# A change to a kernel

A Trainium2 kernel in raw Bass. Each change is traced through the code before it is run; then its result is given, and at the end why.

## The inputs

The reference program's inputs, by name, type and shape:

~~~text
x: float32 [8, 256, 256]
ctx_1024: float32 [8, 256, 256]
mask_1x1xSxS2_ik0: int32 [1, 1, 256, 256]
L0_attn_Wq: float32 [256, 256]
L0_attn_bq: float32 [256]
L0_attn_Wk: float32 [256, 256]
L0_attn_bk: float32 [256]
L0_attn_Wv: float32 [256, 256]
L0_attn_bv: float32 [256]
L0_attn_Wo: float32 [256, 256]
L0_attn_bo: float32 [256]
L0_xattn_Wv: float32 [256, 256]
L0_xattn_bv: float32 [256]
L0_xattn_Wk: float32 [256, 256]
L0_xattn_bk: float32 [256]
L0_xattn_Wq: float32 [256, 256]
L0_xattn_bq: float32 [256]
L0_xattn_Wo: float32 [256, 256]
L0_xattn_bo: float32 [256]
L0_ffn_Wg: float32 [256, 8]
L0_ffn_W1: float32 [8, 256, 1024]
L0_ffn_b1: float32 [8, 1024]
L0_ffn_W2: float32 [8, 1024, 256]
L0_ffn_b2: float32 [8, 256]
~~~

## The kernel

This version passes the check below. Parts that the changes do not touch are left out, as marked.

~~~python
from contextlib import ExitStack
from functools import partial
import concourse.bass as bass
from concourse import mybir
F32 = mybir.dt.float32
F32R = mybir.dt.float32r
BF16 = mybir.dt.bfloat16
I32 = mybir.dt.int32
U32 = mybir.dt.uint32
ALU = mybir.AluOpType
ACT = mybir.ActivationFunctionType
AX = mybir.AxisListType
P = 128
NB = 8
S = 256
# ... lines 16 to 18 left out
HD = D // H
NE = 8
# ... lines 21 to 43 left out
class Step:
    def __init__(self, j, u):
        self.j, self.u = j, u
        self.v = 2 * j + u
        self.p = u
    def back(self, k):
        n = self.u - k
        return Step(self.j + n // 2, n % 2)
    def inside(self, count):
        return not isinstance(self.v, int) or 0 <= self.v < count
LAST_BATCH = Step((NB - 1) // 2, (NB - 1) % 2)
def pipeline(eng, count, lag, body, first):
    for n in range(first):
        body(Step(n // 2, n % 2))
    pairs = (count - first) // 2
    with eng.Fori(first // 2, first // 2 + pairs) as j:
        for u in range(2):
            body(Step(j, u))
    for n in range(first + 2 * pairs, count + lag):
        body(Step(n // 2, n % 2))
def wait_count(eng, sem, count, apart):
    if apart is not None and not isinstance(count, int):
# ... lines 66 to 70 left out
class Event:
# ... lines 72 to 75 left out
    def wait(self, eng, step, k=None, apart=None):
        if isinstance(step.v, int) and step.v < 0:
            return
        n = self.per if k is None else k + 1
        wait_count(eng, self.sem, step.j * (2 * self.per * self.unit) + (step.u * self.per + n) * self.unit, apart)
class ParityDma:
# ... lines 82 to 85 left out
    def wait(self, eng, step, apart=None):
        if isinstance(step.v, int) and step.v < 0:
            return
        wait_count(eng, self.sems[step.p], step.j * (16 * self.per) + 16 * self.per, apart)
class RowsIn:
    def __init__(self, sems):
        self.sems = sems
    def at(self, inst, step):
        early = isinstance(step.v, int) and 2 <= step.v < 4
        inst.then_inc(self.sems[step.v if early else step.p], 16)
    def wait(self, eng, step, apart=None):
        if isinstance(step.v, int) and step.v < 4:
            if step.v >= 0:
                eng.wait_ge(self.sems[step.v], 16)
            return
        wait_count(eng, self.sems[step.p], step.j * 16, apart)
# ... lines 102 to 104 left out
class Core:
    def __init__(self, nc, t, out, ctx):
        self.nc, self.t, self.out, self.ctx = nc, t, out, ctx
        self.e, self.m, self.hi, self.lo = {}, {}, {}, {}
# ... lines 109 to 114 left out
def event(core, name, per=1):
    return Event(sem(core, name), per)
def dma_event(core, name, per=1):
    return ParityDma([sem(core, f"{name}{i}") for i in range(2)], per)
def run(core):
    nc, t = core.nc, core.t
    core.psum = [core.ctx.enter_context(nc.psum_tensor(f"bank{i}", [P, 512], F32)) for i in range(8)]
    top = nc.sbuf_usable_end
    core.base = (nc.sbuf_base + 63) // 64 * 64
    core.cursor = core.base
    core.top = top
# ... lines 126 to 135 left out
    for name, (engine, setup, finish) in programs.items():
        @engine
        def _(eng, name=name, setup=setup, finish=finish):
            core.apart = (eng.alloc_register(f"{name}_count"), core.E["x_first0"])
            setup(core, eng)
            for n in range(-1, NB + 2):
                attention(core, name, eng, Step(n // 2, n % 2))
            pipeline(eng, MAX_TILES, MOE_LAG, lambda it: experts(core, name, eng, it), first=UNROLLED)
            finish(core, eng)
def buffer(core, name, free, dt=F32, parts=P):
# ... lines 146 to 164 left out
    core.cursor = place(NE - 3)
    plan_even_stacks(core)
    assert core.cursor <= place(NE - EARLY)
    core.cursor = places
    plan_odd_stacks(core)
    assert core.cursor <= place(NE - 3)
    core.cursor = zone
    plan_late_experts(core, late_end)
    assert core.cursor <= places
    core.cursor = places
    core.experts_w = buffer(core, "experts_w", [NE * PLACE], F32R)
def plan_shared(core):
    sb = partial(buffer, core)
    core.ident = sb("ident", [P])
    core.ones = sb("ones", [P])
    core.x2_at = core.cursor
    core.x2 = sb("x2", [TT, D])
    core.logits = sb("logits", [TT, NE])
    core.gate_w = sb("gate_w", [KT, NE])
    core.top8 = sb("top8", [TT, 8])
    core.idx8 = sb("idx8", [TT, 8], U32)
    core.tile_expert = sb("tile_expert", [MAX_TILES + 1], I32)
    core.tile_splits = sb("tile_splits", [MAX_TILES + 1], I32)
    core.tile_col = sb("tile_col", [MAX_TILES + 1], I32)
    core.stats = sb("stats", [3, KT, 6])
    core.moments = sb("moments", [3, KT, 2])
    core.rstd = sb("rstd", [3, KT])
    core.minus_half = sb("minus_half", [KT])
    core.neg_ksq = sb("neg_ksq", [KT])
    core.r_den = sb("r_den", [KT])
    core.bias_col = {k: sb("bias_" + "_".join(k), [KT])
                     for k in (("attn", "bq"), ("attn", "bk"), ("attn", "bv"), ("xattn", "bq"), ("xattn", "bk"))}
def plan_late(core):
    sb = partial(buffer, core)
    core.w = {}
    core.tr_hi, core.tr_lo = [None] * 3, [None] * 3
    core.tr_hi[2], core.tr_lo[2] = sb("tr_hi2", [KT, S], F32R), sb("tr_lo2", [KT, S], F32R)
    core.w["xattn", "Wo"] = (sb("xattnWoh", [KT, D], F32R), sb("xattnWol", [KT, D], F32R))
    core.xn_ffn = sb("xn_ffn", [KT, D])
    core.xf_t = sb("xf_t", [KT, S])
def plan_early(core):
    sb = partial(buffer, core)
    core.neg_half = sb("neg_half", [P], F32R)
    for i in range(2):
        core.tr_hi[i], core.tr_lo[i] = sb(f"tr_hi{i}", [KT, S], F32R), sb(f"tr_lo{i}", [KT, S], F32R)
    for n in ("q", "p"):
        core.hi[n], core.lo[n] = sb(n + "_hi", [KT, S], F32R), sb(n + "_lo", [KT, S], F32R)
    core.hi["v"], core.lo["v"] = sb("v_hi", [KT, VCOLS], F32R), sb("v_lo", [KT, VCOLS], F32R)
# ... lines 213 to 215 left out
    core.bias_row = {k: sb("bias_" + "_".join(k), [D])
                     for k in (("attn", "bo"), ("xattn", "bv"), ("xattn", "bo"))}
def plan_even_stacks(core):
    sb = partial(buffer, core)
    core.q_stack, core.k_stack, core.v_aug = ([sb(f"{n}0", shape, dt), None] for n, shape, dt in (
        ("q_stack", [KT, H // KT, S], F32R), ("k_stack", [H // KT, S], F32R), ("v_aug", [KT, H, 32], F32)))
    core.hi["k"], core.lo["k"] = sb("k_hi", [KT, S], F32R), sb("k_lo", [KT, S], F32R)
def plan_odd_stacks(core):
    sb = partial(buffer, core)
    core.q_stack[1] = sb("q_stack1", [KT, H // KT, S], F32R)
    core.k_stack[1] = sb("k_stack1", [H // KT, S], F32R)
    core.v_aug[1] = sb("v_aug1", [KT, H, 32])
    core.exp_ring = sb("exp_ring", [8, 2, S])
    core.heads_t = sb("heads_t", [4, S])
    core.heads = sb("heads", [KT, D])
    core.value_bias = core.heads[:, 0, :].rearrange("p (m n) -> p m n", m=KT)
    core.ident_bf = sb("ident_bf", [P], BF16)
    core.mask_q = sb("mask_q", [KT, S], BF16)
    core.mask_k = sb("mask_k", [KT, S], BF16)
    core.max_hi = sb("max_hi", [S], F32R)
    core.max_lo = sb("max_lo", [S], F32R)
    core.one_rows = core.max_hi[0:1, :]
    core.row_max = sb("row_max", [KT, H])
    core.r_heads = sb("r_heads", [KT, H])
    for n in ("cq", "ck"):
        core.hi[n], core.lo[n] = sb(n + "_hi", [KT, S], F32R), sb(n + "_lo", [KT, S], F32R)
    core.ctx_in = sb("ctx_in", [KT, D])
    core.xn = sb("xn", [KT, D])
    core.xn_cross = sb("xn_cross", [KT, D])
    core.x1 = sb("x1", [KT, D])
    core.full = sb("full", [KT, S])
    core.mask_int = core.full[:, :, :].bitcast(I32)
    core.q_sq, core.k_sq = sb("q_sq", [KT, S]), sb("k_sq", [KT, S])
    core.prob = sb("prob", [KT, S])
    end, core.cursor = core.cursor, core.cursor - 3 * KT * S * 4 + S * 4
    core.norm_hi = sb("norm_hi", [S], F32R)
    core.cursor += S * 4
    core.norm_lo = sb("norm_lo", [S], F32R)
    core.cursor = end
def plan_late_experts(core, late_end):
    sb = partial(buffer, core)
    core.hid_hi = [sb(f"hid_hi{i}", [FT, P], F32R) for i in range(2)]
    core.y = [sb(f"y{i}", [D]) for i in range(2)]
    start = core.cursor
    row_hot, tile_vals = sb("row_hot", [count(1), P], F32R), sb("tile_vals", [count(1), 3, *col_shape(1)], F32R)
    end, core.cursor = core.cursor, start
    core.filler = sb("filler", [2, NE // 2, P])
    assert core.cursor <= end
    core.cursor = start + KT * S * 4
    assert core.cursor == late_end
    core.b1_rows = sb("b1_rows", [P])
# ... lines 267 to 269 left out
    core.cursor = end
    core.b1_cols = sb("b1_cols", [NE * FT])
    core.b2_row = sb("b2_row", [NE * D])
    core.slots_in = [sb(f"slots_in{i}", [D]) for i in range(2)] + more
    core.slots_t = [sb(f"slots_t{i}", [KT, P]) for i in range(2)]
    core.b1_tile = [sb(f"b1_tile{i}", [FT]) for i in range(2)]
    core.gather_now = [sb(f"gather_now{i}", [1], U32) for i in range(2)] + more_now
    core.scatter_now = [sb(f"scatter_now{i}", [1], U32) for i in range(2)]
    core.iota_f = sb("iota_f", [P])
    core.iota_p = sb("iota_p", [TT], I32)
    core.token_f = sb("token_f", [TT])
    core.strict = sb("strict", [P])
    core.choice = sb("choice", [TT, 2])
    core.onehot = sb("onehot", [2, TT, NE])
    core.both = sb("both", [TT, NE])
    start = core.cursor
    core.totals = sb("totals", [TT, NE])
    core.within = sb("within", [TT, NE])
    core.running = [sb(f"running{i}", [TT, NE]) for i in range(2)]
    end, core.cursor = core.cursor, start
    core.cmp_tiles = sb("cmp_tiles", [LAST, NE - 1])
    core.jumps = sb("jumps", [LAST, NE - 1])
    assert core.cursor <= end
    core.cursor = start
    core.tmp = sb("tmp", [3, COLS[1] + 1])
    assert core.cursor <= end
    core.cursor = start
    core.iota_i = sb("iota_i", [P], I32)
    core.cursor = end
    core.rank = sb("rank", [TT, NE])
    core.picked = sb("picked", [2, TT, NE])
    core.slot = sb("slot", [2, TT])
    core.slot_int, core.tile_int, core.row_int = (sb(n, [2, TT], I32) for n in ("slot_int", "tile_int", "row_int"))
    core.slot_tile = sb("slot_tile", [2, TT])
    core.slot_row = sb("slot_row", [2, TT])
    core.first_count = sb("first_count", [NE])
# ... lines 306 to 345 left out
def make_events(core):
# ... lines 347 to 358 left out
    per = dict(
# ... lines 360 to 364 left out
        s_tile=16, t_tile=16, av=4,
        xnT_hi=1, xnT_lo=1, q_hi=2, k_hi=2, q_square=2, q_norm=1, k_square=2, k_norm=1, norm_hi=1, norm_lo=1,
# ... lines 367 to 373 left out
    core.r = {n: sem(core, "r_" + n) for n in
              "vec pool both filler filled prefix counted delta ex slots table tabled idx b1_in b1_t order".split()}
    core.w2_in = [sem(core, f"w2_in{i}") for i in range(2)]
    core.w2 = {n: sem(core, "w2_" + n) for n in "hi lo".split()}
    core.w1_in = dma_event(core, "w1_in")
    core.rows_in = RowsIn([sem(core, f"rows_in{i}") for i in range(4)])
# ... lines 380 to 386 left out
def x2_of(core, b):
    return core.x2[:, bass.ds(b.v * KT, KT), :]
# ... lines 389 to 405 left out
def bias_columns(core, e, key, sem):
    (m, n), dst = key, core.bias_col[key]
    with core.nc.allow_non_contiguous_dma("256 bias values, one per partition"):
        for k in range(KT):
            if m == "xattn":
                col = core.t[f"L0_{m}_{n}"].rearrange("(i c d o) -> c d i o", c=KT, d=HD, o=1)[k]
            else:
                col = core.t[f"L0_{m}_{n}"][k * P:(k + 1) * P].rearrange("(p o) -> p o", o=1)
            loads(core, e, dst[:, k:k + 1], col, sem)
def raw_weight(core, i):
    return core.exp_ring[:, i, :, :]
def weight_pieces(core):
    pieces = []
    for key in SPLIT_WEIGHTS:
        raw, (hi, lo) = raw_weight(core, WEIGHTS.index(key)), core.w[key]
        if key in (("xattn", "Wq"), ("xattn", "Wk")):
            for k in range(KT):
                pieces.append((raw[:, k, :].rearrange("p (i c d) -> p c d i", c=KT, d=HD),
                               *(w[:, k, :].rearrange("p (c d i) -> p c d i", c=KT, d=HD) for w in (hi, lo))))
        else:
            pieces.append((raw, hi[:, :, :], lo[:, :, :]))
# ... lines 427 to 435 left out
def setup_gpsimd(core, e):
# ... lines 437 to 451 left out
    for part, value in ((core.hi["v"], 1.0), (core.lo["v"], 0.0)):
# ... lines 453 to 480 left out
def split_weights(core, name, e, first, count, loads_sem, loads_count):
# ... lines 482 to 484 left out
    for i in range(first, first + count):
        raw, hi, lo = pieces[i]
        if name == "scalar":
            e.activation(hi, raw, ACT.Copy).then_inc(E["weights_split"], 1)
        elif name == "vector":
            e.wait_ge(E["weights_split"], i + 1)
            e.tensor_tensor(lo, raw, hi.bitcast(F32), ALU.subtract).then_inc(E["const_vec"], 1)
# ... lines 492 to 498 left out
def combine_values(core, name, e, part):
# ... lines 500 to 502 left out
    hi, lo = core.w["attn", "Wvo"]
# ... lines 504 to 533 left out
    elif name == "vector":
        if part == 1:
            e.wait_ge(E["value_hi"], 1)
            e.tensor_tensor(lo[:, :, :], core.psum[3][:, :], hi[:, :, :].bitcast(F32), ALU.subtract)\
# ... lines 538 to 579 left out
def attention(core, name, eng, it):
# ... lines 581 to 590 left out
    if name == "sync":
        if it.v == 1:
            for x in range(EARLY):
                load_expert(core, eng, x)
# ... lines 595 to 605 left out
        if it.v == NB:
            core.e["av"].wait(eng, LAST_BATCH.back(1), 3)
            for x in (1, 2):
                load_expert(core, eng, x)
# ... lines 610 to 615 left out
    choosing, placing = it.v == NB, it.v == NB + 1
# ... lines 617 to 633 left out
    if choosing and name == "gpsimd":
        routing_gpsimd(core, eng)
    if choosing and name == "vector":
        memory_over(core, eng)
        routing_choice(core, eng, 0)
    if placing and name == "vector":
# ... lines 640 to 652 left out
    if choosing and name == "tensor":
        prefix_product(core, eng, 0)
    if placing and name == "tensor":
# ... lines 656 to 666 left out
    if placing and name == "tensor":
# ... lines 668 to 681 left out
    if placing and name == "tensor":
        table_product(core, eng, 0, 2)
    at(-1, st_normalise, 0)
    exps(2, 13, 14, 15)
    at(3, st_normalise, 2)
    if choosing and name == "scalar":
        routing_exp(core, eng, 0)
    if choosing and name == "vector":
        routing_counts(core, eng, 0)
        first_tiles(core, eng)
    if placing and name == "tensor":
        table_product(core, eng, 0, 3)
        b1_transpose(core, eng)
    if placing and name == "vector":
        routing_table(core, eng, 0, 2)
        routing_table(core, eng, 0, 3)
        routing_index(core, eng, 0)
        split_expert(core, name, eng, 1)
    if not ahead:
        scores(1, 4, 5)
    if it.v == 0 and name == "tensor":
        eng.wait_ge(core.E["const_vec"], 6)
    at(0, st_project, "cq")
    at(-1, st_transpose, "xnT")
    if not ahead:
        scores(1, 6)
    at(2, st_weighted, 2)
    if not ahead:
        scores(1, 7, 8, 9)
    at(-1, st_project, "k")
    if not ahead:
        scores(1, 10, 11)
    at(-1, st_project, "q")
    at(-1, st_value)
    at(-1, st_key_norms)
    at(-1, st_query_norms)
    at(2, st_weighted, 3)
    if not ahead:
        scores(1, 12, 13)
    at(3, st_router_transpose)
    at(2, st_heads_transposed)
    scores(1, 14, 15)
    at(3, st_router)
    if it.v == 0 and name == "tensor":
        eng.wait_ge(core.E["const_vec"], len(weight_pieces(core)))
    at(0, st_cross_value)
    if choosing and name == "scalar":
        split_expert(core, name, eng, 1)
    at(1, st_maxima)
    at(2, st_transpose, "hT")
    if name == "scalar":
        if it.v == 2:
            split_expert(core, name, eng, 0)
        elif choosing:
            split_expert(core, name, eng, 2)
        elif placing:
            split_expert(core, name, eng, 3)
    elif name == "gpsimd" and 3 <= it.v < 7:
        split_first(core, eng, 2 * (it.v - 3) + 1)
    scores(0, 0, 1, 2)
    at(3, st_best)
    if choosing and name == "vector":
        routing_slots(core, eng, 0)
        routing_table(core, eng, 0, 0)
def bank_free(eng, b, *readers):
    for event, back, k in readers:
        if b.back(back).inside(NB):
            event.wait(eng, b.back(back), k)
            return
def st_moments(core, name, eng, b, it, n):
    stats, eps_done, rstd_done, done = (core.e[f"ln{n}{x}"] for x in ("_stats", "_eps", "_rstd", ""))
    if name == "vector":
        src = core.x1[:, :, :] if n == 1 else x2_of(core, b)
        if n == 0:
            if isinstance(b.v, int) and b.v < 2:
                eng.wait_ge(core.E[f"x_first{b.v}"], 16)
            else:
                eng.wait_ge(core.E["x_rest"], 16)
        elif n == 1:
            core.e["x1"].wait(eng, b, apart=core.apart)
        else:
            core.e["x2"].wait(eng, b, apart=core.apart)
        for t in range(KT):
            stats.at(eng.bn_stats(core.stats[:, n, t, :], src[:, t, :]))
        for t in range(KT):
            stats.wait(eng, b, t, apart=core.apart)
            stats.at(eng.bn_aggr(core.moments[:, n, t, :], core.stats[:, n, t, :]))
    elif name == "gpsimd":
        stats.wait(eng, b, apart=core.apart)
        eps_done.at(eng.tensor_scalar(core.rstd[:, n, :], core.moments[:, n, :, 1], EPS, None, ALU.add))
        eps_done.wait(eng, b)
        rstd_done.at(eng.tensor_tensor(core.rstd[:, n, :], core.rstd[:, n, :], core.minus_half[:, :], ALU.pow))
def st_normalise(core, name, eng, b, it, n):
    rstd_done, done = core.e[f"ln{n}_rstd"], core.e[f"ln{n}"]
# ... lines 776 to 789 left out
    elif name == "gpsimd" and n == 0:
        bias = core.bias_row["attn", "bo"][:, :].rearrange("p (o n) -> p o n", o=1).to_broadcast([P, KT, D])
        done.wait(eng, b)
        if isinstance(b.v, int) and b.v == 0:
# ... lines 794 to 805 left out
def st_transpose(core, name, eng, b, it, which):
# ... lines 807 to 809 left out
    }[which]
    done, hi, lo = (core.e[x] for x in (f"p_{which}", f"{which}_hi", f"{which}_lo"))
    ps = core.psum[bank]
    if name == "tensor":
        if which == "xnT":
            bank_free(eng, b, (core.e["ctxT_lo"], 1, 0))
        elif which == "hT":
            bank_free(eng, b, (core.e["gate"], 1, 0), (core.e["v_split"], -3, 0))
        elif which == "ctxT":
            bank_free(eng, b, (core.e["hT_lo"], 3, 0), (core.e["v_split"], 0, 0))
        elif which == "xcT":
            core.e["x1"].wait(eng, b, 0)
        if which == "ctxT":
            core.ctx_loaded.wait(eng, b)
        else:
            {"xnT": core.e["ln0"], "hT": core.e["headsN"], "xcT": core.e["ln1"]}[which].wait(eng, b)
# ... lines 826 to 830 left out
    elif name == "scalar":
        done.wait(eng, b)
        if which == "xnT":
            core.e["p_cq"].wait(eng, b.back(1), 0)
        elif which == "hT":
            core.e["p_y2"].wait(eng, b.back(1), 0)
        elif which == "ctxT":
            core.e["p_cv"].wait(eng, b.back(1), 0)
        elif which == "xcT":
            core.e["p_v"].wait(eng, b, 0)
        hi.at(eng.activation(core.tr_hi[res][:, :, :], ps[:, :], ACT.Copy))
    elif name == "vector":
        hi.wait(eng, b)
        if which == "xnT":
            core.e["p_cq"].wait(eng, b.back(1), 0)
        elif which == "hT":
            core.e["p_y2"].wait(eng, b.back(1), 0)
        elif which == "ctxT":
            core.e["p_cv"].wait(eng, b.back(1), 0)
        elif which == "xcT":
            core.e["p_v"].wait(eng, b, 0)
        lo.at(eng.tensor_tensor(core.tr_lo[res][:, :, :], ps[:, :], core.tr_hi[res][:, :, :].bitcast(F32),
# ... lines 853 to 861 left out
def st_project(core, name, eng, b, it, which):
# ... lines 863 to 865 left out
    }[which]
    hi, lo = core.hi[which], core.lo[which]
    done, rounded, split = (core.e[x] for x in (f"p_{which}", f"{which}_hi", f"{which}_split"))
    bias = core.bias_col[m, "b" + n]
    source = {"q": core.e["xnT_lo"], "k": core.e["xnT_lo"], "ck": core.e["ctxT_lo"], "cq": core.e["xcT_lo"]}[which]
    ps = core.psum[bank]
    if name == "tensor":
        if which == "q":
            bank_free(eng, b, (core.e["ck_split"], 1, 1))
        elif which == "k":
            bank_free(eng, b, (core.e["cq_split"], 1, 1))
        elif which == "cq":
            core.e["xcT_lo"].wait(eng, b, 0)
        elif which == "ck":
            core.e["x1"].wait(eng, b, 1)
        source.wait(eng, b)
        w_hi, w_lo = core.w[m, "W" + n]
        for c in range(KT):
            mm = split_product(
                eng, ps[:, c * S:(c + 1) * S],
                [(w_hi[:, k, c * P:(c + 1) * P], w_lo[:, k, c * P:(c + 1) * P]) for k in range(KT)],
                [(core.tr_hi[tr][:, k, :], core.tr_lo[tr][:, k, :]) for k in range(KT)])
        done.at(mm)
    elif name == "scalar":
        done.wait(eng, b)
        if which in ("q", "k"):
            core.e["p_s1"].wait(eng, b.back(1))
        elif which == "cq":
            core.q_stacked.wait(eng, b.back(1))
        else:
            core.k_stacked.wait(eng, b.back(1))
        for c in range(KT):
            rounded.at(eng.activation(hi[:, c, :], ps[:, c * S:(c + 1) * S], ACT.Identity,
                                      bias=bias[:, c:c + 1]))
        if which in ("q", "k"):
            if which == "k":
                core.e["p_ksq"].wait(eng, b.back(1))
            dst_sq, ev = (core.q_sq, core.e["q_square"]) if which == "q" else (core.k_sq, core.e["k_square"])
            for c in range(KT):
                ev.at(eng.activation(dst_sq[:, c, :], ps[:, c * S:(c + 1) * S], ACT.Square, bias=bias[:, c:c + 1]))
    elif name == "gpsimd" and which == "q":
        core.e["q_square"].wait(eng, b)
        core.e["q_norm"].at(eng.tensor_tensor(core.q_sq[:, 0, :], core.q_sq[:, 0, :], core.q_sq[:, 1, :], ALU.add))
    elif name == "gpsimd" and which == "k":
        core.e["k_square"].wait(eng, b)
        core.e["k_norm"].at(eng.tensor_tensor(core.k_sq[:, 0, :], core.k_sq[:, 0, :], core.k_sq[:, 1, :], ALU.add))
    elif name == "vector":
        if which == "q":
            core.e["q_square"].wait(eng, b)
        elif which == "k":
            core.e["k_square"].wait(eng, b)
        else:
            rounded.wait(eng, b)
        for c in range(KT):
            split.at(eng.scalar_tensor_tensor(lo[:, c, :], ps[:, c * S:(c + 1) * S], bias[:, c:c + 1],
                                              hi[:, c, :].bitcast(F32), ALU.add, ALU.subtract))
    elif name == "sync" and which in ("ck", "cq"):
        rounded.wait(eng, b, apart=core.apart)
        core.e["t_tile"].wait(eng, b.back(2), apart=core.apart)
        if which == "cq" and isinstance(b.v, int) and b.v < 2:
            eng.wait_ge(core.E["stacks_zero"], b.v + 1)
        parts = (hi, hi, lo) if which == "cq" else (hi, lo, hi)
        for r in (0, 1, 2) if which == "cq" else (0, 2, 1):
            if parts[r] is lo:
                split.wait(eng, b, apart=core.apart)
            for c in range(KT):
                rows = slice((3 * c + r) * HD, (3 * c + r + 1) * HD)
                if which == "cq":
                    core.q_stacked.at(eng.dma_start(core.q_stack[b.p][rows, c, :, :].bitcast(F32),
                                                    parts[r][:, c, :].bitcast(F32)), b)
                else:
                    core.k_stacked.at(eng.dma_start(core.k_stack[b.p][rows, :, :].bitcast(F32),
                                                    parts[r][:, c, :].bitcast(F32)), b)
def st_value(core, name, eng, b, it):
    ps = core.psum[2]
    if name == "tensor":
        core.e["xnT_lo"].wait(eng, b, 0)
        w_hi, w_lo = core.w["attn", "Wvo"]
        for t in range(KT):
            mm = split_product(
                eng, ps[:, t * D:(t + 1) * D],
                [(core.tr_hi[0][:, k, t * P:(t + 1) * P], core.tr_lo[0][:, k, t * P:(t + 1) * P]) for k in range(KT)],
                [(w_hi[:, k, :], w_lo[:, k, :]) for k in range(KT)])
        core.e["p_v"].at(mm)
    elif name == "scalar":
        core.e["p_v"].wait(eng, b)
        core.e["p_o"].wait(eng, b.back(1))
        core.e["v_hi"].at(eng.activation(core.hi["v"][:, :, 0:D], ps[:, :].rearrange("p (t n) -> p t n", t=KT),
                                         ACT.Copy))
    elif name == "vector":
        core.e["v_hi"].wait(eng, b)
        core.e["v_split"].at(eng.tensor_tensor(core.lo["v"][:, :, 0:D], ps[:, :].rearrange("p (t n) -> p t n", t=KT),
                                               core.hi["v"][:, :, 0:D].bitcast(F32), ALU.subtract))
def st_key_norms(core, name, eng, b, it):
    ps = core.psum[1]
    if name == "tensor":
        core.e["k_split"].wait(eng, b, 1)
        core.e["k_norm"].wait(eng, b)
        for kt in range(KT):
            mm = eng.matmul(ps[:, kt:kt + 1], core.k_sq[:, 0, kt * P:(kt + 1) * P], core.ones[:, 0:1],
                            start=True, stop=True)
        core.e["p_ksq"].at(mm)
    elif name == "vector":
        core.e["p_ksq"].wait(eng, b)
        core.e["e1"].wait(eng, b.back(1))
        core.e["ksq"].at(eng.tensor_scalar(core.neg_ksq[:, :], ps[:, 0:KT], -1.0, None, ALU.mult))
def st_query_norms(core, name, eng, b, it):
    if name == "scalar":
        core.e["q_norm"].wait(eng, b)
        core.e["norm_hi"].at(eng.activation(core.norm_hi[:, :], core.q_sq[:, 0, :], ACT.Copy))
    elif name == "gpsimd":
        core.e["norm_hi"].wait(eng, b)
        core.e["norm_lo"].at(eng.tensor_tensor(core.norm_lo[:, :], core.q_sq[:, 0, :],
                                               core.norm_hi[:, :].bitcast(F32), ALU.subtract))
def st_rbf(core, name, eng, b, it):
    ps = core.psum[0]
    if name == "tensor":
        bank_free(eng, b, (core.e["m_lo"], 2, 0))
        core.e["q_split"].wait(eng, b)
        core.e["k_split"].wait(eng, b)
        for kt in range(KT):
            rows = slice(kt * P, (kt + 1) * P)
            split_product(
                eng, ps[:, kt * S:(kt + 1) * S],
                [(core.hi["k"][:, c, rows], core.lo["k"][:, c, rows]) for c in range(KT)],
                [(core.hi["q"][:, c, :], core.lo["q"][:, c, :]) for c in range(KT)], skip=True, start=kt == 0, stop=False)
        core.e["norm_lo"].wait(eng, b)
        for part in (core.norm_hi, core.norm_lo):
            mm = eng.matmul(ps[:, :], core.neg_half[:, :], bc(part[:, :], [P, KT, S], 1), start=False,
                            stop=part is core.norm_lo, skip_group_check=True)
        core.e["p_s1"].at(mm)
    elif name == "scalar":
        core.e["p_s1"].wait(eng, b)
        core.e["ksq"].wait(eng, b)
        core.e["e2"].wait(eng, b.back(1))
        for kt in range(KT):
            core.e["e1"].at(eng.activation(core.full[:, kt, :], ps[:, kt * S:(kt + 1) * S], ACT.Exp,
                                        bias=core.neg_ksq[:, kt:kt + 1], scale=2.0))
        core.e["e1"].wait(eng, b)
        core.e["p_split"].wait(eng, b.back(1))
        core.e["e2"].at(eng.activation(core.prob[:, :, :], core.full[:, :, :], ACT.Exp))
        core.e["e2"].wait(eng, b)
        core.e["p_o"].wait(eng, b.back(1))
        core.e["p_hi"].at(eng.activation(core.hi["p"][:, :, :], core.prob[:, :, :], ACT.Copy))
def st_rbf_split(core, name, eng, b, it):
    if name == "vector":
        core.e["p_hi"].wait(eng, b)
        core.e["p_split"].at(eng.tensor_tensor(core.lo["p"][:, :, :], core.prob[:, :, :],
                                               core.hi["p"][:, :, :].bitcast(F32), ALU.subtract))
def st_rbf_out(core, name, eng, b, it):
    banks = (core.psum[1], core.psum[0])
    if name == "tensor":
        bank_free(eng, b, (core.e["x2"], 3, 0), (core.e["cv"], 1, 1), (core.e["ksq"], 0, 0))
        core.e["v_split"].wait(eng, b)
        core.e["p_split"].wait(eng, b)
        for qt in range(KT):
            if qt == 1:
                core.e["e1"].wait(eng, b, 1)
            rows = slice(qt * P, (qt + 1) * P)
            mm = split_product(
                eng, banks[qt][:, 0:VCOLS],
                [(core.hi["p"][:, kt, rows], core.lo["p"][:, kt, rows]) for kt in range(KT)],
                [(core.hi["v"][:, kt, :], core.lo["v"][:, kt, :]) for kt in range(KT)])
# ... lines 1029 to 1114 left out
def st_exps(core, name, eng, b, it, n):
# ... lines 1116 to 1118 left out
    if name == "tensor":
# ... lines 1120 to 1132 left out
        core.e["t_tile"].at(mm)
    elif name == "scalar":
        core.e["t_tile"].wait(eng, b, n)
# ... lines 1136 to 1221 left out
            for t in range(KT):
                mm = eng.transpose(ps[:, c * S + t * P:c * S + (t + 1) * P],
                                   core.xn_ffn[:, t, c * P:(c + 1) * P], core.ident[:, :])
        core.e["p_xfT"].at(mm)
    elif name == "scalar":
        core.e["p_xfT"].wait(eng, b)
        core.e["p_gate"].wait(eng, b.back(1))
        core.e["xfT"].at(eng.activation(core.xf_t[:, :, :], ps[:, :], ACT.Copy))
def st_router(core, name, eng, b, it):
    ps = core.psum[2]
    if name == "tensor":
        core.e["xfT"].wait(eng, b)
        for t in range(KT):
            for c in range(KT):
                mm = eng.matmul(ps[:, t * NE:(t + 1) * NE], core.xf_t[:, c, t * P:(t + 1) * P],
                                core.gate_w[:, c, :], start=c == 0, stop=c == KT - 1)
        core.e["p_gate"].at(mm)
    elif name == "vector":
        core.e["p_gate"].wait(eng, b)
        core.e["gate"].at(eng.tensor_copy(core.logits[:, bass.ds(b.v * KT, KT), :],
                                       ps[:, 0:KT * NE].rearrange("p (t n) -> p t n", t=KT)))
def memory_over(core, eng):
    core.e["p_cv"].wait(eng, LAST_BATCH)
    core.e["cv"].wait(eng, LAST_BATCH)
    core.e["resid1"].wait(eng, LAST_BATCH)
def experts_sync(core, e):
    t, r = core.t, core.r
    memory_over(core, e)
    for x in range(NE):
        rows = t["L0_ffn_b1"][NE - 1 - x].rearrange("(f p) -> f p", p=P)
        e.dma_start(core.b1_rows[x * FT:(x + 1) * FT, :], rows).then_inc(r["b1_in"], 16)
    load_expert(core, e, 3)
    for x in range(NE):
        row = t["L0_ffn_b2"][NE - 1 - x:NE - x, :]
        loads(core, e, core.b2_row[:, x * D:(x + 1) * D], row.partition_broadcast(P), core.E["experts_b"])
def experts_rest_sync(core, e):
    e.wait_ge(core.r["order"], 1)
    e.wait_ge(core.E["residual_early"], 16 * EARLY_BATCHES)
    ex_load(core, "sync", e, Step(0, 0))
    e.wait_ge(core.r["table"], 4)
    ex_load(core, "sync", e, Step(0, 1))
    core.e["t_tile"].wait(e, LAST_BATCH)
    load_expert(core, e, 7)
    core.e["p_hT"].wait(e, LAST_BATCH)
    for x in (4, 5, 6):
        load_expert(core, e, x)
def load_expert(core, eng, x):
    n = SPLIT_ORDER.index(x)
    if n >= 2:
        loaded(core, eng, n - 2)
    loads(core, eng, expert_part(core, x, 1).bitcast(F32).rearrange("p (k n) -> p k n", k=FT),
          core.t["L0_ffn_W2"][x].rearrange("(k p) n -> p k n", p=P), core.w2_in[n % 2])
def loaded(core, eng, n):
    eng.wait_ge(core.w2_in[n % 2], 16 * (n // 2 + 1))
def expert_part(core, x, part):
    start = (NE - 1 - x) * PLACE + part * FT * D
    return core.experts_w[:, start:start + FT * D]
def split_first(core, eng, piece):
    width = FT * D // PIECES
    hi, lo = (expert_part(core, 0, part)[:, piece * width:(piece + 1) * width] for part in range(2))
    eng.wait_ge(core.w2["hi"], 1)
    rest = eng.tensor_tensor(lo, lo.bitcast(F32), hi.bitcast(F32), ALU.subtract)
    if piece == PIECES - 1:
        rest.then_inc(core.w2["lo"], 1)
def split_expert(core, name, eng, x):
    n = SPLIT_ORDER.index(x)
    hi, lo = expert_part(core, x, 0), expert_part(core, x, 1)
    if name == "scalar":
        loaded(core, eng, n)
        eng.activation(hi, lo.bitcast(F32), ACT.Copy).then_inc(core.w2["hi"], 1)
    elif name == "vector":
        eng.wait_ge(core.w2["hi"], n + 1)
        if n == 1:
            eng.wait_ge(core.w2["lo"], 1)
        eng.tensor_tensor(lo, lo.bitcast(F32), hi.bitcast(F32), ALU.subtract).then_inc(core.w2["lo"], 1)
def routing_gpsimd(core, e):
    pool = core.r["pool"]
    memory_over(core, e)
    e.iota(core.iota_i[:, :], pattern=[[1, P]], base=0, channel_multiplier=0).then_inc(pool, 1)
    e.wait_ge(pool, 1)
    e.tensor_copy(core.iota_f[:, :], core.iota_i[:, :]).then_inc(pool, 1)
    e.affine_select(out=core.strict[:, :], in_=core.ones[:, :], compare_op=ALU.is_gt, fill=0.0, base=0,
                    pattern=[[1, P]], channel_multiplier=-1).then_inc(pool, 1)
    e.iota(core.iota_p[:, :], pattern=[[P, TT]], base=1, channel_multiplier=1).then_inc(pool, 1)
# ... lines 1306 to 1355 left out
def routing_choice(core, e, g):
    r, part = core.r, PARTS[g]
    n = part.stop - part.start
    core.e["best"].wait(e, Step(*divmod(part.stop // KT - 1, 2)))
# ... lines 1360 to 1425 left out
def filler_product(core, e, half):
    e.wait_ge(core.r["counted"], 2)
    e.wait_ge(core.r["filler"], half + 1)
    for x in range(NE // 2):
        col = 3 * P + half * NE // 2 + x
        for tt in range(2):
            mm = e.matmul(core.psum[7][:, col:col + 1], core.filler[:, tt, x, :], core.token_f[:, tt:tt + 1],
# ... lines 1433 to 1475 left out
def tile_tables(core, e, first, n):
# ... lines 1477 to 1483 left out
    e.tensor_copy(core.tile_splits[:, first:first + n], core.loads_f[:, 0:n]).then_inc(core.r["order"], 1)
# ... lines 1485 to 1536 left out
def routing_index(core, e, g):
# ... lines 1538 to 1546 left out
        settle(core, e)
        e.tensor_tensor(core.slot_weight[g][:, :], core.table[g][:, 1, :], core.table[g][:, 2, :], ALU.add)\
            .then_inc(r["tabled"], 1)
    else:
        settle(core, e)
        for a in range(3):
            whole = core.table[1][:, a, 0:COLS[1]].rearrange("p (e t) -> p e t", e=NE)[:, :, 0:TA]
            link(core, e.tensor_tensor(whole, whole, core.table[0][:, a, :].rearrange("p (e t) -> p e t", e=NE),
                                       ALU.add))
        settle(core, e)
        link(core, e.tensor_tensor(core.slot_weight[g][:, :], core.table[g][:, 1, :], core.table[g][:, 2, :],
                                   ALU.add))
    link(core, e.tensor_scalar(core.gather_idx[g][:, :], ids, -1.0, 0.0, ALU.add, ALU.max))
    if g == 1:
        link(core, e.tensor_tensor(core.first_ids[:, :], core.first_ids[:, :],
                                   ids[:, 0:COLS[1]].rearrange("p (e t) -> p e t", e=NE)[:, :, 0], ALU.add))
        settle(core, e)
        link(core, e.tensor_copy(core.spare[:, 0:COLS[1]].rearrange("p (e t) -> p e t", e=NE),
                                 bc(core.first_ids[:, :], [P, NE, TT], 2)))
        settle(core, e)
        link(core, e.scalar_tensor_tensor(out=tmp[:, 2, 0:n], in0=ids, scalar=0.0, in1=core.spare[:, :],
                                          op0=ALU.is_equal, op1=ALU.mult))
        settle(core, e)
        link(core, e.scalar_tensor_tensor(out=core.scatter_idx[1][:, :], in0=ids, scalar=-1.0, in1=tmp[:, 2, 0:n],
                                          op0=ALU.add, op1=ALU.add))
    settle(core, e)
    e.tensor_copy(core.jump[:, :], core.taken[:, :]).then_inc(r["idx"], 1)
def experts(core, name, eng, it):
    n = it.v if isinstance(it.v, int) else None
    def at(lag, fn):
        b = it.back(lag)
        if b.inside(MAX_TILES):
            fn(core, name, eng, b)
    if name == "sync":
        if n == FIRST:
            eng.wait_ge(core.r["order"], 2)
        if n is None or n >= 2:
            at(0, ex_load)
    elif name == "gpsimd":
        if n == 0:
            eng.wait_ge(core.r["idx"], 1)
            for b in (3, 4):
                core.xn_stored.wait(eng, Step(b // 2, b % 2))
        if n == FIRST:
            eng.wait_ge(core.r["idx"], 2)
            for b in (6, 7):
                core.xn_stored.wait(eng, Step(b // 2, b % 2))
        if n == 0:
            for b in range(4):
                ex_gather(core, name, eng, Step(b // 2, b % 2))
        elif n in (2, 3):
            at(-2, ex_gather)
        elif n is None or n >= 6:
            at(0, ex_gather)
        if n == 1:
            st_moments(core, name, eng, LAST_BATCH, it, 2)
        at(4, ex_scatter)
    elif name == "tensor":
        if n == 1:
            st_output(core, name, eng, LAST_BATCH, it)
        at(1, ex_rows_t)
        at(2, ex_hidden)
        if n == 2:
            st_router_transpose(core, name, eng, LAST_BATCH, it)
        if n == 3:
            st_router(core, name, eng, LAST_BATCH, it)
        elif n == 4:
            prefix_product(core, eng, 1)
        at(3, ex_out)
        if n in (5, 6):
            filler_product(core, eng, n - 5)
        elif n in (7, 8, 9, 10):
            table_product(core, eng, 1, n - 7)
    elif name == "scalar":
        at(1, ex_rows_t)
        if n == 1:
            split_expert(core, name, eng, 7)
        elif n == 4:
            split_expert(core, name, eng, 6)
        at(2, ex_hidden)
        if n == 2:
            split_expert(core, name, eng, 4)
        elif n == 3:
            split_expert(core, name, eng, 5)
        if n == 2:
            store_residual(core, eng, LAST_BATCH)
            store_normalised(core, eng, LAST_BATCH)
            st_router_transpose(core, name, eng, LAST_BATCH, it)
        if n == 4:
            routing_exp(core, eng, 1)
    elif name == "vector":
        at(1, ex_bias)
        if n == 0:
            split_expert(core, name, eng, 2)
        elif n == 1:
            st_output(core, name, eng, LAST_BATCH, it)
            st_moments(core, name, eng, LAST_BATCH, it, 2)
            split_expert(core, name, eng, 3)
            st_normalise(core, name, eng, LAST_BATCH, it, 2)
            split_expert(core, name, eng, 7)
        elif n == 3:
            split_expert(core, name, eng, 4)
        at(2, ex_hidden)
        if n == 3:
            split_expert(core, name, eng, 5)
            st_router(core, name, eng, LAST_BATCH, it)
            st_best(core, name, eng, LAST_BATCH, it)
            routing_choice(core, eng, 1)
            split_expert(core, name, eng, 6)
        if n == 11:
            routing_index(core, eng, 1)
        at(3, ex_out)
        if n == 4:
            routing_counts(core, eng, 1)
            filler_rows(core, eng)
            filler_hot(core, eng, 0)
        elif n == 5:
            filler_hot(core, eng, 1)
            routing_slots(core, eng, 1)
        elif n in (6, 7, 8, 9):
            if n == 6:
                filler_columns(core, eng)
            routing_table(core, eng, 1, n - 6)
        elif n == 10:
            last_tiles(core, eng)
def expert_of(core, eng, b):
    if isinstance(b.v, int) and (eng, b.v) in core.known:
        return core.known[eng, b.v]
    x = tile_number(core, eng, b)
    if isinstance(b.v, int):
        core.known[eng, b.v] = x
    return x
def tile_number(core, eng, b):
    return eng.value_load(core.tile_expert[0:1, bass.ds(b.v, 1)], min_val=0, max_val=NE - 1)
def column_of(core, eng, b):
    g = 0 if isinstance(b.v, int) and b.v < FIRST else 1
    return g, eng.value_load(core.tile_col[0:1, bass.ds(b.v, 1)], min_val=0, max_val=COLS[g] + g - 1)
def gather_buffers(core, b):
    n = b.v if isinstance(b.v, int) and 2 <= b.v < 4 else b.p
    return core.slots_in[n], core.gather_now[n]
def ex_gather(core, name, eng, b):
    rows, now = gather_buffers(core, b)
    before = b.back(4 if isinstance(b.v, int) and b.v < 6 else 2)
    core.rows_in.wait(eng, before, apart=core.apart)
    g, col = column_of(core, eng, b)
    core.m["gnow"].at(eng.tensor_copy(now[:, :], core.gather_idx[g][:, bass.ds(col, 1)]))
    core.m["gnow"].wait(eng, b, apart=core.apart)
    core.m["xT"].wait(eng, before, apart=core.apart)
    core.rows_in.at(eng.indirect_dma_start(
        rows[:, :], None, core.xn_dram[0:PARTS[g].stop * P, :],
        bass.IndirectOffsetOnAxis(ap=now[:, :], axis=0)), b)
def ex_scatter(core, name, eng, b):
    core.rows_out.wait(eng, b.back(2), apart=core.apart)
    g, col = column_of(core, eng, b)
    core.m["snow"].at(eng.tensor_copy(core.scatter_now[b.p][:, :], core.scatter_idx[g][:, bass.ds(col, 1)]))
    core.m["snow"].wait(eng, b, apart=core.apart)
    core.m["y"].wait(eng, b, apart=core.apart)
    if isinstance(b.v, int) and b.v == 0:
        eng.wait_ge(core.E["residual_early"], 16 * EARLY_BATCHES)
        eng.wait_ge(core.E["residual_out"], 16 * (NB - EARLY_BATCHES))
    core.rows_out.wait(eng, b.back(1), apart=core.apart)
    core.rows_out.at(eng.indirect_dma_start(
        core.out_rows, bass.IndirectOffsetOnAxis(ap=core.scatter_now[b.p][:, :], axis=0),
        core.y[b.p][:, :], None, compute_op=ALU.add), b)
def ex_rows_t(core, name, eng, b):
    ps = core.psum[0]
    if name == "tensor":
        core.rows_in.wait(eng, b)
        core.m["slots_t"].wait(eng, b.back(1))
        for c in range(KT):
            mm = eng.transpose(ps[:, c * P:(c + 1) * P], gather_buffers(core, b)[0][:, c * P:(c + 1) * P],
                               core.ident[:, :])
        core.m["xT"].at(mm)
    elif name == "scalar":
        core.m["xT"].wait(eng, b)
        core.m["hid"].wait(eng, b.back(2))
        core.m["slots_t"].at(eng.activation(core.slots_t[b.p][:, :, :], ps[:, 0:KT * P], ACT.Copy))
def ex_load(core, name, eng, b):
    core.m["hid"].wait(eng, b.back(2), apart=core.apart)
    x = expert_of(core, eng, b)
    rows = core.t["L0_ffn_W1"].rearrange("e (k p) n -> p e k n", p=P)
    core.w1_in.at(eng.dma_start(core.w1_now[b.p][:, :, :].rearrange("p (e k) n -> p e k n", e=1),
                                rows[:, bass.ds(x * -1 + (NE - 1), 1), :, :]), b)
def ex_bias(core, name, eng, b):
    x = expert_of(core, eng, b)
    core.m["h"].wait(eng, b.back(2))
    core.m["b1t"].at(eng.tensor_copy(core.b1_tile[b.p][:, :], core.b1_cols[:, bass.ds(x * FT, FT)]))
def ex_hidden(core, name, eng, b):
    half_tiles = FT // 2
    banks = [core.psum[3 + 2 * b.p + half] for half in range(2)]
    if name == "tensor":
        core.w1_in.wait(eng, b)
        core.m["slots_t"].wait(eng, b)
        for half in range(2):
            core.m["h"].wait(eng, b.back(2), half)
            for f in range(half_tiles):
                for c in range(KT):
                    start = (half * half_tiles + f) * P
                    mm = eng.matmul(banks[half][:, f * P:(f + 1) * P], core.w1_now[b.p][:, c, start:start + P],
                                    core.slots_t[b.p][:, c, :], start=c == 0, stop=c == KT - 1)
            core.m["hid"].at(mm)
    elif name == "scalar":
        core.m["b1t"].wait(eng, b)
        core.m["hid_lo"].wait(eng, b.back(1))
        for half in range(2):
            core.m["hid"].wait(eng, b, half)
            for f in range(half_tiles):
                g = half * half_tiles + f
                act = eng.activation(core.hid[:, g, :], banks[half][:, f * P:(f + 1) * P],
                                     ACT.Relu, bias=core.b1_tile[b.p][:, g:g + 1])
            core.m["h"].at(act)
            if half == 0:
                core.m["out"].wait(eng, b.back(2))
            core.m["h"].wait(eng, b, half)
            part = slice(half * half_tiles, (half + 1) * half_tiles)
            core.m["hid_hi"].at(eng.activation(core.hid_hi[b.p][:, part, :], core.hid[:, part, :], ACT.Copy))
    elif name == "vector":
        core.m["hid_hi"].wait(eng, b)
        core.m["hid_lo"].at(eng.tensor_tensor(core.hid_lo[b.p][:, :, :], core.hid[:, :, :],
                                              core.hid_hi[b.p][:, :, :].bitcast(F32), ALU.subtract))
def ex_out(core, name, eng, b):
    ps = core.psum[1 + b.p]
    if name == "tensor":
        x = expert_of(core, eng, b)
        if isinstance(b.v, int) and b.v < 3:
            splits = eng.value_load(core.tile_splits[0:1, bass.ds(b.v, 1)], min_val=1, max_val=NE)
            eng.wait_ge(core.w2["lo"], splits)
        elif isinstance(b.v, int) and b.v == 3:
            eng.wait_ge(core.w2["lo"], NE)
        core.m["hid_hi"].wait(eng, b)
        core.m["y"].wait(eng, b.back(2), 0)
        if isinstance(b.v, int) and b.v == 1:
            core.e["gate"].wait(eng, LAST_BATCH)
        for term, (left, part) in enumerate(((core.hid_hi, 0), (core.hid_hi, 1), (core.hid_lo, 0))):
            if term == 2:
                core.m["hid_lo"].wait(eng, b)
            for f in range(FT):
                mm = eng.matmul(ps[:, 0:D], left[b.p][:, f, :],
                                core.experts_w[:, bass.ds(x * PLACE + (part * FT * D + f * D), D)],
                                start=term == 0 and f == 0, stop=term == 2 and f == FT - 1)
        core.m["out"].at(mm)
    elif name == "vector":
        x = expert_of(core, eng, b)
        core.m["out"].wait(eng, b)
        core.rows_out.wait(eng, b.back(2))
        if isinstance(b.v, int) and b.v == 0:
            eng.wait_ge(core.E["experts_b"], 16 * NE)
            core.xn_stored.wait(eng, LAST_BATCH)
        g, col = column_of(core, eng, b)
        core.m["y"].at(eng.tensor_tensor(core.y[b.p][:, :], ps[:, 0:D], core.b2_row[:, bass.ds(x * D, D)], ALU.add))
        core.m["y"].wait(eng, b, 0)
        core.m["y"].at(eng.tensor_scalar(core.y[b.p][:, :], core.y[b.p][:, :],
                                      core.slot_weight[g][:, bass.ds(col, 1)], None, ALU.mult))
def finish_gpsimd(core, e):
    pass
def finish_scalar(core, e):
    pass
def finish_tensor(core, e):
    pass
def finish_sync(core, e):
    for i in (MAX_TILES - 2, MAX_TILES - 1):
        core.rows_out.wait(e, Step(i // 2, i % 2))
def finish_vector(core, e):
    pass
INPUTS = ["x", "ctx_1024", "mask_1x1xSxS2_ik0"] + [
    f"L0_{m}_{n}" for m in ("attn", "xattn") for n in ("Wq", "bq", "Wk", "bk", "Wv", "bv", "Wo", "bo")] + [
    f"L0_ffn_{n}" for n in ("Wg", "W1", "b1", "W2", "b2")]
def kernel(**inputs):
    import numpy as np
    import concourse.bacc as bacc
    from concourse.bass_utils import run_bass_kernel_spmd
    nc = bacc.Bacc("TRN2", target_bir_lowering=False, num_devices=1)
    arrays = {n: np.ascontiguousarray(inputs[n]) for n in INPUTS}
    handles = {n: nc.dram_tensor(n, a.shape, mybir.dt.from_np(a.dtype), kind="ExternalInput").ap()
               for n, a in arrays.items()}
    out = nc.dram_tensor("out", (NB, S, D), F32, kind="ExternalOutput").ap()
    build(nc, handles, out)
    result = run_bass_kernel_spmd(nc, [arrays], core_ids=[0])
    return result.results[0]["out"]
~~~

## The check

Each version is built for the chip and then run in the instruction-level simulator with its race detector on. The run must end, and the outputs must be finite and agree with the reference within bounds. A version can fail by a data race, a semaphore race, a deadlock, NaN or inf, wrong values, a read of memory that it has not written, or a refusal by the build. The simulator fills memory that was never written with NaN and refuses most reads of bytes that still belong to an earlier tile.

## Change 1, to the kernel above

~~~diff
--- before.py
+++ after.py
@@ -910,12 +910,7 @@
         core.e["k_square"].wait(eng, b)
         core.e["k_norm"].at(eng.tensor_tensor(core.k_sq[:, 0, :], core.k_sq[:, 0, :], core.k_sq[:, 1, :], ALU.add))
     elif name == "vector":
-        if which == "q":
-            core.e["q_square"].wait(eng, b)
-        elif which == "k":
-            core.e["k_square"].wait(eng, b)
-        else:
-            rounded.wait(eng, b)
+        rounded.wait(eng, b)
         for c in range(KT):
             split.at(eng.scalar_tensor_tensor(lo[:, c, :], ps[:, c * S:(c + 1) * S], bias[:, c:c + 1],
                                               hi[:, c, :].bitcast(F32), ALU.add, ALU.subtract))
@@ -981,6 +976,7 @@
     ps = core.psum[0]
     if name == "tensor":
         bank_free(eng, b, (core.e["m_lo"], 2, 0))
+        core.e["q_square"].wait(eng, b)
         core.e["q_split"].wait(eng, b)
         core.e["k_split"].wait(eng, b)
         for kt in range(KT):
~~~

### Trace

1. The diff, hunk by hunk.
- Hunk 1, vector branch of `st_project`: for "q" and "k" the waits on `q_square` and `k_square` become `rounded.wait(eng, b)`, that is `q_hi` or `k_hi`. "cq" and "ck" keep their wait. It touches the projection bank `ps`, `hi`, `lo`, `bias` and the increments of `q_split` and `k_split`.
- Hunk 2, tensor branch of `st_rbf`: adds `core.e["q_square"].wait(eng, b)` before the matmuls into `psum[0]`. No new buffer, shape or operand.

2. Counts. `per` gives `q_hi=2, k_hi=2, q_square=2, k_square=2`, one increment per `c` in `range(KT)`, so KT is 2. With S = 256 the slices are `ps[:, 0:256]` and `ps[:, 256:512]` of one `[P, 512]` fp32 tensor, which is one 2 KiB bank, on all partitions. `Event.wait` with `k=None` waits for `j*2*per + (u*per + per)`, times `unit`. The definition of `unit` is left out; it is taken as 1 here. Batch 0 waits for 2, batch 3 (j=1, u=1) for 4+4 = 8, batch 7 for 12+4 = 16. The new vector wait and the old one use the same numbers on different semaphores.

3. Scalar order for "k", batch 0. After `done.wait`: two Identity activations read `ps` and raise `k_hi` to 1, then 2. Next comes `core.e["p_ksq"].wait(eng, b.back(1))`, which returns at once for v = -1. Then two `ACT.Square` activations read `ps[:, 0:256]` and `ps[:, 256:512]` and raise `k_square` to 2. So ScalarE reads the bank twice more after `k_hi` reaches 2.

4. Is the data that VectorE needs ready? `scalar_tensor_tensor` reads `ps`, `bias` and `hi[:, c, :]`. `hi` is written by the Identity activations, and `k_hi >= 2` covers both halves. `ps` was complete at `done`, which ScalarE waited on before those activations. The operands are unchanged, with one PSUM tensor input. The read-after-write chain is closed by `rounded.wait`.

5. Can VectorE and ScalarE now be in the bank together? Before, VectorE began after `k_square >= 2`, when ScalarE's last read had completed. Now it is released at `k_hi >= 2`, the point where ScalarE goes on to the Squares. No printed line makes the Squares wait on `k_split`, and none makes the split wait on `k_square`. The Trainium skill, "PSUM — Partial Sum Buffer", states that two different engines on one bank and quadrant collide even when both only read, and even at disjoint columns. The ScalarE Square and the VectorE split of batch 0 are unordered reads of one bank: a bank conflict. The same holds for "q" (`q_hi >= 2` against `q_square`) and for batches 3 and 7 at counts 8 and 16.

6. Does a later TensorE write lose its order too? The bank numbers of the projections are left out. Printed waits: `st_key_norms` writes `psum[1]` after `k_split` and after `k_norm`, and GpSimd raises `k_norm` only after `k_square`, so that write follows the Squares. `st_rbf` writes `psum[0]` after `q_split`, which used to imply `q_square`; hunk 2 restores that link directly. Hunk 2 therefore repairs TensorE against ScalarE for "q". It does nothing for VectorE against ScalarE in step 5.

7. Other orders carried by the removed waits. `q_split` and `k_split` implied that `q_sq` and `k_sq` were written. Their readers wait on their own: GpSimd has `core.e["q_square"].wait(eng, b)` and `core.e["k_square"].wait(eng, b)`. The vector write of `lo` must follow the previous batch's reads in `st_rbf`; ScalarE waits `p_s1` of `b.back(1)` before the Identity activations, and `rounded` carries that on. That write-after-read is closed.

8. Can the new tensor wait hang or be met wrongly? `q_square` is raised only by ScalarE, whose queue is strict FIFO, so the count 2, 8 or 16 names one event. In the passing code `q_split` for batch b already depended on `q_square` for b, and TensorE waited on `q_split` at the next line. The new wait adds no edge to the graph, so no cycle forms. `q_hi` and `k_hi` gain VectorE as a waiter at monotone counts from one engine, which is unambiguous.

9. Weighing. Build, counts, data readiness and liveness hold. The one fault found is in step 5: ScalarE's Square reads and VectorE's split reads of the same projection bank have no semaphore between them, from batch 0 on and on every schedule. It first appears at `at(-1, st_project, "k")`. The doubt is whether the detector reports two readers in one bank; the skill counts that pairing as a collision. The forecast is a PSUM bank conflict reported as a data race.

Verdict before the run: it fails with a data race (chance of passing: 17 in 100).

### Result

The version failed with a data race.

~~~text
PsumBankConflict: PSUM bank conflict (core 0): DVE READ(bank1) and the earlier Activation READ(bank1) both use PSUM bank 1, partitions 0-31, and nothing orders them: the earlier instruction is Activation instruction #14 and engine DVE is only synchronized with Activation instructions through #12.
Prior Instruction I-2170 : ACT Activation out=[dt.float32@k_sq_130_set+256:[[512, 128], [1, 256]]] in=[dt.float32@bank1_set+256:[[512, 128], [1, 256]], dt.float32@bias_attn_bk_66_set+1:[[2, 128], [1, 1]], 1, 0] func=ActivationFunctionType.Square  update:S[e_k_square]++1
Current Instruction I-9737 : DVE TensorScalarPtr wait:S[e_k_hi]>=2 out=[dt.float32r@k_lo_106_set:[[512, 128], [1, 256]]] in=[dt.float32@bank1_set:[[512, 128], [1, 256]], dt.float32@bias_attn_bk_66_set:[[2, 128], [1, 1]], dt.float32@k_hi_105_set:[[512, 128], [1, 256]]] op0=AluOpType.add reverse0=False op1=AluOpType.subtract reverse1=False apply_transpose=False is_tensor_scalar_addr=False is_scalar_tensor_tensor=True is_tensor_tensor_scan=False negate_second_output=False  update:S[e_k_split]++1
~~~

## Trying a fix

Step 5 found it: I-9737, the DVE split of "k", waits only for `k_hi` >= 2, synchronising with Activation through #12. I-2170, the Square of the second half and Activation #14, still reads bank1. The repair must order the two readers for "k" and "q".

~~~diff
--- before.py
+++ after.py
@@ -899,4 +899,5 @@
                                       bias=bias[:, c:c + 1]))
         if which in ("q", "k"):
+            split.wait(eng, b)
             if which == "k":
                 core.e["p_ksq"].wait(eng, b.back(1))
~~~

VectorE still starts at `rounded`, as the change wants, and the Squares now follow both split reads. The later TensorE writes in `st_key_norms` and `st_rbf` stay ordered after the Squares, through `k_norm` and the added `q_square` wait. The new risk is a cycle: ScalarE now waits for VectorE within `st_project`. VectorE needs only the Identity activations there, and the printed stage order is shared, so a deadlock would likely need a left-out line in another order. Chance of passing: 88 in 100.

The patched version passed the check.

The run confirms that ScalarE's wait on `split` removes the conflict and closes no cycle in the simulator; the patched version was not run on a chip. It cures the fault and keeps VectorE's early start at `rounded`, but gives up the Squares' freedom to run before the split. That `q_square` orders the later TensorE write for "q" is a guess at its left-out bank number, and no run tested hunk 2 alone.

## Why change 1 failed

The rule that decides the case is in the Trainium skill, "PSUM — Partial Sum Buffer": two engines may not use one bank and quadrant at once, even when both only read and their columns are disjoint. Before the change, VectorE's waits on `q_square` and `k_square` protected these lines, because ScalarE's last read of the bank had then completed. A chip would be harmed too where the two reads overlap in time: that page reports status 1004 and mostly wrong data for colliding readers (not run).

The trace in hindsight. Step 5 decided it, building on the scalar order in step 3; both hold. The counts 2, 8 and 16 recompute. Step 2 took `unit` as 1 from left-out lines, and the 2 in the message's wait agrees with it. Step 6 rested on left-out bank numbers: the message gives bank 1 for "k", while bank 0 for "q" stays a guess. The doubt in step 9 is settled: the detector reports two readers in one bank. The second conflict named, for "q", was not reported before the run stopped; the patched version orders both projections with the same line.

To carry over. When a wait before a PSUM access is moved to an earlier event of another engine, list that engine's later accesses to the same bank and quadrant. Two engines that only read it, even at disjoint columns, must still be ordered, directly or through other waits.
